# A change to a kernel

A Trainium2 kernel in raw Bass. Each change is traced through the code before it is run; then its result is given, and at the end why.

## The inputs

From the reference program:

~~~python
kernel_name = 'mk_conv_seq_d1_conv_nhwc64_3acdc1'
_drawn_inputs = setup_inputs
def setup_inputs(seed: int = 0):
    np.random.seed(seed)
    _w = jnp.asarray
    def _rec_inputs():
        import jax
        import jax.numpy as jnp
        _gk = jax.random.key(seed)
        x = -0.000125 + 0.9999 * jax.random.normal(jax.random.fold_in(_gk, 1), (8, 128, 512, 64), jnp.float32)
        return x
    x = _rec_inputs()
    def _L0_conv_setup():
        import jax, jax.numpy as jnp
        import numpy as np
        B, C, N, T = (8, 128, 512, 64)
        key = jax.random.key(seed)
        ks = jax.random.split(key, 16)
        s = 0.05
        return {'x': jax.random.normal(ks[0], (B, C, N, T), jnp.float32), 'W_w': jax.random.normal(ks[1], (C, C), jnp.float32) * s, 'W_b': jax.random.normal(ks[2], (C,), jnp.float32) * s, 'conv_w': jax.random.normal(ks[3], (C, C), jnp.float32) * s, 'conv_b': jax.random.normal(ks[4], (C,), jnp.float32) * s, 'theta': jax.random.normal(ks[5], (C, C), jnp.float32) * s, 'memory': jax.random.normal(ks[6], (N, C), jnp.float32) * s, 'a_vec': jax.random.uniform(ks[7], (2 * C, 1), jnp.float32) * s, 'cw': jax.random.normal(ks[8], (N, N), jnp.float32) * s, 'cwa': jax.random.normal(ks[9], (N, N), jnp.float32) * s, 'fc_w': jax.random.normal(ks[10], (1, 2), jnp.float32) * s, 'fc_b': jax.random.normal(ks[11], (1,), jnp.float32) * s, 'emb': jax.random.normal(ks[12], (1, C, N, 1), jnp.float32), 'cheb': jax.random.normal(ks[13], (1, N, N), jnp.float32)}
    _L0_conv_all = _L0_conv_setup()
    _L0_conv_in = {k: v for k, v in _L0_conv_all.items() if k in ('W_w', 'W_b', 'conv_w', 'conv_b', 'theta', 'memory', 'a_vec', 'cw', 'cwa', 'fc_w', 'fc_b', 'emb', 'cheb', )}
    del _L0_conv_all
    return {
        "x": x,
        "L0_conv_W_w": _L0_conv_in["W_w"],
        "L0_conv_W_b": _L0_conv_in["W_b"],
        "L0_conv_conv_w": _L0_conv_in["conv_w"],
        "L0_conv_conv_b": _L0_conv_in["conv_b"],
        "L0_conv_theta": _L0_conv_in["theta"],
        "L0_conv_memory": _L0_conv_in["memory"],
        "L0_conv_a_vec": _L0_conv_in["a_vec"],
        "L0_conv_cw": _L0_conv_in["cw"],
        "L0_conv_cwa": _L0_conv_in["cwa"],
        "L0_conv_fc_w": _L0_conv_in["fc_w"],
        "L0_conv_fc_b": _L0_conv_in["fc_b"],
        "L0_conv_emb": _L0_conv_in["emb"],
        "L0_conv_cheb": _L0_conv_in["cheb"],
    }
def setup_inputs(seed=0):
    import zlib
    import numpy as np
    out = dict(_drawn_inputs(seed))
    spreads = {}
    factors = {'L0_conv_W_w': 7.439,
     'L0_conv_W_b': 4.09,
     'L0_conv_conv_w': 3.678,
     'L0_conv_theta': 3.4,
     'L0_conv_memory': 200.0,
     'L0_conv_a_vec': 8.0,
     'L0_conv_cw': 8.0,
     'L0_conv_cwa': 200.0,
     'L0_conv_fc_w': 200.0,
     'L0_conv_conv_b': 8.0}
    for name, (base, spread) in spreads.items():
        noise = np.random.default_rng([zlib.crc32(name.encode()), seed]).standard_normal(out[name].shape)
        drawn = base * np.exp(spread * noise) if base else spread * noise
        out[name] = jnp.asarray(drawn.astype(out[name].dtype))
    for name, factor in factors.items():
        out[name] = (out[name] * factor).astype(out[name].dtype)
    return out
~~~

## The kernel

This version passes the check below. Parts that the changes do not touch are left out, as marked.

~~~python
from contextlib import ExitStack
import numpy as np
import concourse.bass as bass
from concourse import mybir
F32 = mybir.dt.float32
F32R = mybir.dt.float32r
I32 = mybir.dt.int32
ALU = mybir.AluOpType
ACT = mybir.ActivationFunctionType
AX = mybir.AxisListType
B, C, N, T = 8, 128, 512, 64
P = 128
NT = N // P
KEEP = int(N * 0.8)
SCALE = float(np.float32(1.0) / np.sqrt(np.float32(C)))
BODY = 8
TURNS = T // BODY
LOOP_TURNS = 4
HALF = NT // 2
PAIRS = BODY // 2
POOL_PAIRS = 3
SPAN = PAIRS + POOL_PAIRS
POOL_ADDS = {0: 0, 1: 1, 2: 2, 4: 3, 5: 4, 6: 5}
SEARCHES = 6
BITS = (LOOP_TURNS + 1) * SEARCHES
SLOTS = BITS + SEARCHES
FIRST = BODY - SEARCHES
ENOUGH = 2 * KEEP - 1 - N
ZBUF = 4
BIG = 2.0 * N
CHMIX0, ZSUM0, ZL0, NODE0, SCALED0, ROW0, RELU0, SUMS0 = 2, 2, 1, 4, 2, 2, 1, 1
STEPS = 50
def build(nc, x, w_nat, w_t, w_b, theta_t, conv_t, conv_b, mem_t, a_vec, cw, cwa, fc, emb, bits_f, bits_i, cand0, out):
    with ExitStack() as ctx:
        def sb(name, shape, dt=F32):
            return ctx.enter_context(nc.sbuf_tensor(name, shape, dt))
        def ps(name, shape):
            return ctx.enter_context(nc.psum_tensor(name, shape, F32))
        def sem(name):
            return ctx.enter_context(nc.semaphore(name))
# ... lines 41 to 46 left out
        adj_hi = sb("adj_hi", [P, NT, N], F32R)
        adj_lo = sb("adj_lo", [P, NT, N], F32R)
        prob = sb("prob", [P, NT, N])
        work = sb("work", [P, NT, 2, N])
        cw_sb = sb("cw_sb", [P, NT, N])
        cwa_sb = sb("cwa_sb", [P, NT, N])
        x_hi = sb("x_hi", [P, 2, N], F32R)
        x_lo = sb("x_lo", [P, 2, N], F32R)
        zsum = sb("zsum", [P, NT, P])
        z_hi = sb("z_hi", [P, ZBUF, NT, P], F32R)
        z_lo = sb("z_lo", [P, ZBUF, NT, P], F32R)
        scaled = sb("scaled", [P, 2, N])
        hT = sb("hT", [P, N])
# ... lines 60 to 66 left out
        mixT = sb("mixT", [P, P])
        pT = sb("pT", [P, P])
        p_split = sb("p_split", [P, 2, P], F32R)
        pb_row = sb("pb_row", [P, P])
        wb_sb = sb("wb_sb", [P, 1])
        wb_t = sb("wb_t", [P, 1])
        cb_sb = sb("cb_sb", [P, 1])
# ... lines 74 to 93 left out
        lsum = sb("lsum", [P, NT])
        lrec = sb("lrec", [P, NT])
# ... lines 96 to 98 left out
        ps_mix = [ps(f"ps_mix{i}", [P, 2 * N]) for i in range(2)]
        ps_out = [ps(f"ps_out{i}", [P, N]) for i in range(2)]
# ... lines 101 to 103 left out
        pair_out = [sem(f"pair_out{i}") for i in range(PAIRS)]
        staged_d = [sem(f"staged_d{i}") for i in range(PAIRS)]
        staged_p = [sem(f"staged_p{i}") for i in range(PAIRS)]
        pre = sem("pre")
        pre_sb = sem("pre_sb")
        xh_ready = sem("xh_ready")
        xl_ready = sem("xl_ready")
        chmix_done = sem("chmix_done")
        zpart = sem("zpart")
        zsum_ready = sem("zsum_ready")
        zh_ready = sem("zh_ready")
        zl_ready = sem("zl_ready")
        node_done = sem("node_done")
        scaled_ready = sem("scaled_ready")
        row_done = sem("row_done")
# ... lines 119 to 133 left out
        logit_sum = sem("logit_sum")
        lneg_ready = sem("lneg_ready")
        lexp_done = sem("lexp_done")
        lrec_ready = sem("lrec_ready")
        prob_ready = sem("prob_ready")
        counted = sem("counted")
        missed = sem("missed")
# ... lines 141 to 143 left out
        balanced = sem("balanced")
        masked = sem("masked")
        ahi_ready = sem("ahi_ready")
        alo_dve = sem("alo_dve")
        alo_pool = sem("alo_pool")
        dve_step = sem("dve_step")
        N_CONST = 16 * 15
        MAKE_START = [0, 3, 6, 9]
        MASK_START = [0, 3, BODY, BODY + 3]
        PROJECT_H, PROJECT_WH = BODY + 2, BODY + 4
        def at(start, u, offset):
            return [i for i in range(NT) if start[i] + offset == u]
        def cands(k):
            return k + (1 if isinstance(k, int) and k < SEARCHES else 2)
        block = ctx.enter_context(nc.Block())
        @block.sync
        def _(sp):
            def load_x(g_pair, s):
                sp.dma_start(x_in[:, s, :, :], x_flat[g_pair]).then_inc(pair_in[s], 16)
            x_flat = x.rearrange("b q c k n -> (b q) c k n")
            o_flat = out.rearrange("b q c k n -> (b q) c k n")
            def stream_d(r, turn, s):
                sp.dma_start(stage_d[:, s, :, :], x[r, turn * SPAN + s]).then_inc(staged_d[s], 16)
            def stream_p(r, turn, s):
                sp.dma_start(stage_p[:, s, :, :], x[r, turn * SPAN + (PAIRS + s)]).then_inc(staged_p[s], 16)
            def stream_last(r, s):
                sp.dma_start(stage_p[:, s, :, :], x[r, LOOP_TURNS * SPAN + s]).then_inc(staged_p[s], 16)
            def summed(r, turn, s):
                sp.wait_ge(sums_d, r * (T // 2) + turn * BODY + (2 * s + 2 + SUMS0))
                sp.nop(nofuse=True)
                if s < POOL_PAIRS:
                    sp.wait_ge(sums_p, r * (T // 2) + turn * (2 * POOL_PAIRS) + (2 * s + 2 + SUMS0))
                sp.nop(nofuse=True)
            def next_stream(r, turn, s):
                summed(r, turn, s)
                stream_d(r, turn + 1, s)
                if s < POOL_PAIRS:
                    stream_p(r, turn + 1, s)
            def last_stream(r, s):
                if s < POOL_PAIRS:
                    summed(r, LOOP_TURNS - 1, s)
                stream_last(r, s)
# ... lines 186 to 189 left out
            for dst, src in ((w_sb, w_nat), (wT_sb, w_t), (thT_sb, theta_t), (cvT_sb, conv_t), (memT_sb, mem_t),
                             (emb_sb, emb), (wb_sb, w_b), (cb_sb, conv_b), (a_sb, a_vec), (bitf_sb, bits_f),
                             (biti_sb, bits_i), (cand0_sb, cand0)):
                sp.dma_start(dst[:, :], src).then_inc(consts_in, 16)
            sp.dma_start(fc_sb[:, :], fc.to_broadcast([P, 3])).then_inc(consts_in, 16)
            with sp.Fori(0, LOOP_TURNS - 1) as turn:
                for s in range(PAIRS):
# ... lines 197 to 203 left out
            def move(g_pair, s, last=False):
                sp.wait_ge(row_done, g_pair * 2 + (2 * s + 2 + ROW0))
                sp.dma_start(o_flat[g_pair + s], o_out[:, s, :, :]).then_inc(pair_out[s], 16)
                if not last:
                    load_x(g_pair + (PAIRS + s), s)
            def batch(b, main, sums, last=False):
                g_pair = b * (T // 2)
                r = b + 2
                if sums:
                    sp.wait_ge(sums_d, r * (T // 2) + SUMS0)
                    sp.nop(nofuse=True)
                    sp.wait_ge(sums_p, r * (T // 2) + SUMS0)
                    sp.nop(nofuse=True)
                    for s in range(PAIRS):
                        stream_d(r, 0, s)
                        if s < POOL_PAIRS:
                            stream_p(r, 0, s)
                if main:
                    for k in range(2):
                        for s in range(PAIRS):
                            move(g_pair + k * PAIRS, s)
                if sums or main:
                    with sp.Fori(0, LOOP_TURNS - 1) as turn:
                        for s in range(PAIRS):
                            if main:
                                move(g_pair + turn * PAIRS + 2 * PAIRS, s)
                            if sums:
                                next_stream(r, turn, s)
                for k in (5, 6, 7):
                    for s in range(PAIRS):
                        if main:
                            move(g_pair + k * PAIRS, s, last and k == 7)
                        if sums and k == 5:
                            last_stream(r, s)
# ... lines 238 to 245 left out
        def _(pe):
            pe.sem_inc(chmix_done, CHMIX0)
            pe.sem_inc(node_done, NODE0)
            pe.wait_ge(consts_in, N_CONST)
            nc.tensor.matmul(ps_adj[:, 0, 0:P], thT_sb[:, :], cvT_sb[:, :], start=True, stop=True).then_inc(pre, 1)
            pe.wait_ge(pre_sb, 1)
            nc.tensor.matmul(ps_adj[:, 1, 0:P], w_sb[:, :], mixT[:, :], start=True, stop=True).then_inc(pre, 1)
            pe.wait_ge(pre_sb, 2)
            nc.tensor.matmul(ps_adj[:, 0, 0:P], wb_sb[:, 0:1].to_broadcast([P, P]), mixT[:, :], start=True, stop=True).then_inc(pre, 1)
            pe.wait_ge(pre_sb, 5)
            def project_h(r):
                pe.wait_ge(sums_d, r * (T // 2) + (T // 2 + SUMS0))
                pe.wait_ge(sums_p, r * (T // 2) + (T // 2 + SUMS0))
                pe.wait_ge(relu_done, r * NT + RELU0)
                nc.tensor.matmul(ps_adj[:, 0, :], wT_sb[:, :], xs_d[:, :], start=True, stop=False)
                nc.tensor.matmul(ps_adj[:, 0, :], wT_sb[:, :], xs_p[:, :], start=False, stop=True).then_inc(h_ps, 1)
            def project_wh(r):
                pe.wait_ge(h_sb, r + 1)
                nc.tensor.matmul(ps_adj[:, 1, :], a_sb[:, 1:2].to_broadcast([P, P]), hT[:, :], start=True, stop=True)
                for i in range(NT):
                    last = nc.tensor.matmul(ps_adj[:, 0, i:i + 1], hT[:, i * P:(i + 1) * P], a_sb[:, 0:1], start=True, stop=True)
                last.then_inc(wh_ps, 1)
            def scores(a, i):
                if i == 0:
                    pe.wait_ge(erow_ready, a + 1)
                    pe.wait_ge(wh1_ready, a + 1)
                else:
                    pe.wait_ge(relu_done, a * NT + i + RELU0)
                h_i = hT[:, i * P:(i + 1) * P]
                nc.tensor.matmul(ps_adj[:, 0, :], h_i, memT_sb[:, :], start=True, stop=True)
                nc.tensor.matmul(ps_adj[:, 1, :], h_i, hT[:, :], start=True, stop=True).then_inc(s_done, 1)
            def make(a, u):
                for i in at(MAKE_START, u, 0):
                    scores(a, i)
            def project(r, u):
                if u == PROJECT_H:
                    project_h(r)
                if u == PROJECT_WH:
                    project_wh(r)
            def channel_mix(g, u):
                pe.wait_ge(xl_ready, g + (u + 1))
                pe.wait_ge(zsum_ready, g + (u - 1 + ZSUM0))
                o = ps_mix[u % 2]
                for i in range(NT):
                    c = i * 2 * P
                    nc.tensor.matmul(o[:, c:c + 2 * P], x_hi[:, u % 2, i * P:(i + 1) * P], p_split[:, :, :].rearrange("p s d -> p (s d)"), start=True, stop=False)
                    last = nc.tensor.matmul(o[:, c:c + P], x_lo[:, u % 2, i * P:(i + 1) * P], p_split[:, 0, :], start=False, stop=True)
                last.then_inc(chmix_done, 1)
            def node_mix(b, g, u, first=False):
                pe.wait_ge(zl_ready, g + (u + 1 + ZL0))
                pe.wait_ge(scaled_ready, g + (u - 1 + SCALED0))
                o = ps_out[u % 2][:, :]
                for i in range(NT):
                    if first:
                        if i < NT - 1:
                            pe.wait_ge(alo_dve, b * (NT - 1) + (i + 1))
                        else:
                            pe.wait_ge(alo_pool, b + 1)
                    nc.tensor.matmul(o, z_hi[:, u % ZBUF, i, :], adj_hi[:, i, :], start=i == 0, stop=False)
                    nc.tensor.matmul(o, z_hi[:, u % ZBUF, i, :], adj_lo[:, i, :], start=False, stop=False)
                    last = nc.tensor.matmul(o, z_lo[:, u % ZBUF, i, :], adj_hi[:, i, :], start=False, stop=i == NT - 1)
                last.then_inc(node_done, 1)
            def turn_of(b, g, main, side, k=None, last=False):
                for u in range(BODY):
                    if main and not (last and u >= BODY - 2):
                        channel_mix(g, u + 2)
                    side(u)
                    if main:
                        node_mix(b, g, u, first=k == 0 and u == 0)
            def batch(b, main, adjacency, sums, last=False):
                a, r, g = b + 1, b + 2, b * T
                for k in range(2):
                    turn_of(b, g + k * BODY, main, lambda u: adjacency and make(a, u + k * BODY), k)
                if main:
                    with pe.Fori(0, LOOP_TURNS) as turn:
                        turn_of(b, g + turn * BODY + 2 * BODY, main, lambda u: None)
                for k in range(2):
                    turn_of(b, g + (6 + k) * BODY, main, lambda u: sums and project(r, u + k * BODY), last=last and k == 1)
# ... lines 324 to 333 left out
        def _(act):
            act.wait_ge(pre, 1)
            nc.scalar.copy(mixT[:, :], ps_adj[:, 0, 0:P]).then_inc(pre_sb, 1)
            act.wait_ge(pre, 2)
            nc.scalar.copy(pT[:, :], ps_adj[:, 1, 0:P]).then_inc(pre_sb, 1)
            act.wait_ge(pre_sb, 2)
            nc.scalar.copy(p_split[:, 0, :], pT[:, :]).then_inc(pre_sb, 1)
            nc.scalar.mul(wb_t[:, :], wb_sb[:, :], float(T))
            act.wait_ge(pre, 3)
            nc.scalar.copy(pb_row[:, :], ps_adj[:, 0, 0:P]).then_inc(pre_sb, 1)
            act.sem_inc(relu_done, RELU0)
            act.wait_ge(pre_sb, 5)
            def take_h(r):
                act.wait_ge(h_ps, r + 1)
                nc.scalar.activation(hT[:, :], ps_adj[:, 0, :], ACT.Identity, bias=wb_t[:, 0:1]).then_inc(h_sb, 1)
            def take_e(r):
                act.wait_ge(wh_ps, r + 1)
                nc.scalar.copy(e_row[:, :], ps_adj[:, 1, :]).then_inc(erow_ready, 1)
            def exps(a, i):
                act.wait_ge(smax_ready, a * NT + (i + 1))
                w = work[:, i, :, :]
                nc.scalar.activation(w.rearrange("p s m -> p (s m)"), ps_adj[:, :, :].rearrange("p s m -> p (s m)"), ACT.Relu, scale=SCALE).then_inc(relu_done, 1)
                act.wait_ge(relu_done, a * NT + (i + 1 + RELU0))
                nc.scalar.activation(w[:, 0, :], w[:, 0, :], ACT.Exp, bias=sneg[:, i, 0:1], accum_out=ssum[:, i, 0:1])
                nc.scalar.activation(w[:, 1, :], w[:, 1, :], ACT.Exp, bias=sneg[:, i, 1:2], accum_out=ssum[:, i, 1:2]).then_inc(exp_done, 1)
            def row_exp(a, i):
                act.wait_ge(lneg_ready, a * NT + (i + 1))
                nc.scalar.activation(prob[:, i, :], prob[:, i, :], ACT.Exp, bias=lneg[:, i:i + 1], accum_out=lsum[:, i:i + 1]).then_inc(lexp_done, 1)
            def normalise(a, i):
                act.wait_ge(lrec_ready, a * NT + (i + 1))
                nc.scalar.mul(prob[:, i, :], prob[:, i, :], lrec[:, i:i + 1]).then_inc(prob_ready, 1)
            def make(a, u):
                for i in at(MAKE_START, u, 1):
                    exps(a, i)
                for i in at(MAKE_START, u, 5):
                    row_exp(a, i)
                for i in at(MAKE_START, u, 6):
                    normalise(a, i)
                if u >= BODY + FIRST:
                    search(a, u - BODY - FIRST, range(HALF))
            def search(a, k, tiles):
                act.wait_ge(cand_ready, a * (SLOTS + 2) + cands(k))
                for i in tiles:
                    last = nc.scalar.activation(sign[:, i, :], prob[:, i, :], ACT.Sign, bias=cand[:, i:i + 1].bitcast(F32), accum_out=count[:, i:i + 1])
                last.then_inc(counted, 1)
            def mask(a, r, u, sums):
                for i in at(MASK_START, u, 1):
                    act.wait_ge(kth_ready, a * NT + (i + 1))
                    nc.scalar.activation(sign[:, i, :], prob[:, i, :], ACT.Sign, bias=kth_neg[:, i:i + 1], accum_out=balance[:, i:i + 1]).then_inc(signed, 1)
                    act.wait_ge(signed, a * NT + (i + 1))
                    nc.scalar.activation(work[:, i, 1, :], sign[:, i, :], ACT.Square, accum_out=unequal[:, i:i + 1]).then_inc(balanced, 1)
                if sums and u == PROJECT_H:
                    take_h(r)
                if sums and u == PROJECT_WH:
                    take_e(r)
                if FIRST <= u < BODY:
                    search(a, BITS + u - FIRST, range(HALF, NT))
            def split_adj(b):
                act.wait_ge(node_done, b * T + NODE0)
                for i in range(NT):
                    act.wait_ge(masked, b * NT + (i + 1))
                    nc.scalar.copy(adj_hi[:, i, :], prob[:, i, :]).then_inc(ahi_ready, 1)
            def split_x(g, u, turns):
                if u % 2 == 0:
                    act.wait_ge(pair_in[u // 2 % PAIRS], (turns + u // BODY) * 16 + 16)
                act.wait_ge(chmix_done, g + (u - 1 + CHMIX0))
                nc.scalar.copy(x_hi[:, u % 2, :], x_in[:, u // 2 % PAIRS, u % 2, :]).then_inc(xh_ready, 1)
            def split_z(g, u):
                act.wait_ge(zsum_ready, g + (u + 1 + ZSUM0))
                act.wait_ge(node_done, g + (u + 1 - ZBUF + NODE0))
                nc.scalar.copy(z_hi[:, u % ZBUF, :, :], zsum[:, :, :]).then_inc(zh_ready, 1)
            def turn_of(b, g, turns, main, side, k=None, last=False):
                for u in range(BODY):
                    if main:
                        if not (last and u >= BODY - 1):
                            split_z(g, u + 1)
                        if k == 0 and u == 0:
                            split_adj(b)
                        if not (last and u >= BODY - 3):
                            split_x(g, u + 3, turns)
                    side(u)
            def batch(b, main, adjacency, sums, last=False):
                a, r, g, n = b + 1, b + 2, b * T, b * TURNS
                for k in range(2):
                    turn_of(b, g + k * BODY, n + k, main, lambda u: adjacency and make(a, u + k * BODY), k)
                with act.Fori(0, LOOP_TURNS) as turn:
                    turn_of(b, g + turn * BODY + 2 * BODY, n + turn + 2, main, lambda u: adjacency and u >= FIRST and search(a, turn * SEARCHES + (SEARCHES + u - FIRST), range(NT)))
                for k in range(2):
                    turn_of(b, g + (6 + k) * BODY, n + 6 + k, main, lambda u: adjacency and mask(a, r, u + k * BODY, sums), last=last and k == 1)
            take_h(0)
            take_e(0)
            batch(-1, False, True, True)
            for u in range(2):
                split_x(0, u, 0)
            split_z(0, 0)
            split_x(0, 2, 0)
            with act.Fori(0, B - 2) as b:
                batch(b, True, True, True)
            batch(B - 2, True, True, False)
            batch(B - 1, True, False, False, last=True)
        @block.gpsimd
        def _(pool):
            pool.sem_inc(row_done, ROW0)
# ... lines 437 to 439 left out
            def clear(r):
                if not (isinstance(r, int) and r == 0):
                    pool.wait_ge(h_ps, r)
                    pool.nop(nofuse=True)
                nc.gpsimd.memset(xs_p[:, :], 0.0).then_inc(cleared_p, 1)
            def add(n, slot_half):
                pool.wait_ge(sums_p, n + SUMS0)
                nc.gpsimd.tensor_tensor(xs_p[:, :], xs_p[:, :], stage_p[:, slot_half // 2, slot_half % 2, :], ALU.add).then_inc(sums_p, 1)
            def add_time(r, turn, u):
                if u in POOL_ADDS:
                    j = POOL_ADDS[u]
                    if j == 0:
                        pool.wait_ge(cleared_p, r + 1)
                    if j % 2 == 0:
                        pool.wait_ge(staged_p[j // 2], r * (16 * (LOOP_TURNS + 1)) + turn * 16 + 16)
                    add(r * (T // 2) + turn * (2 * POOL_PAIRS) + j, j)
            def add_last(r, u):
                if u % 2 == 0:
                    fills = LOOP_TURNS + 1 if u // 2 < POOL_PAIRS else 1
                    pool.wait_ge(staged_p[u // 2], r * (16 * fills) + 16 * fills)
                add(r * (T // 2) + (T // 2 - BODY + u), u)
            def make(a, u):
                for i in at(MAKE_START, u, 3):
                    pool.wait_ge(attn_ready, a * NT + (i + 1))
                    w0 = work[:, i, 0, :]
                    nc.gpsimd.tensor_tensor(w0, w0, cwa_sb[:, i, :], ALU.mult).then_inc(weighted, 1)
                    pool.wait_ge(weighted, a * NT + (i + 1))
                    nc.gpsimd.tensor_tensor(prob[:, i, :], prob[:, i, :], w0, ALU.add).then_inc(logit_sum, 1)
            def split_adj(b):
                pool.wait_ge(ahi_ready, b * NT + NT)
                nc.gpsimd.tensor_tensor(adj_lo[:, NT - 1, :], prob[:, NT - 1, :], adj_hi[:, NT - 1, :], ALU.subtract).then_inc(alo_pool, 1)
            def split_x(g, u):
                pool.wait_ge(xh_ready, g + (u + 1))
                nc.gpsimd.tensor_tensor(x_lo[:, u % 2, :], x_in[:, u // 2 % PAIRS, u % 2, :], x_hi[:, u % 2, :], ALU.subtract).then_inc(xl_ready, 1)
            def add_skip(g, u, turns):
                if u % 2 == 0:
                    pool.wait_ge(pair_out[u // 2], turns * 16 + 16)
                pool.wait_ge(scaled_ready, g + (u + 1 + SCALED0))
                nc.gpsimd.tensor_tensor(o_out[:, u // 2, u % 2, :], scaled[:, u % 2, :], x_in[:, u // 2, u % 2, :], ALU.add).then_inc(row_done, 1)
            def turn_of(b, g, turns, main, side, k=None, last=False):
                for u in range(BODY):
                    if main:
                        if k == 0 and u == 0:
                            split_adj(b)
                        if not (last and u >= BODY - 4):
                            split_x(g, u + 4)
                        add_skip(g, u, turns)
                    side(u)
            def batch(b, main, adjacency, sums, last=False):
                a, r, g, n = b + 1, b + 2, b * T, b * TURNS
                if sums:
                    clear(r)
                for k in range(2):
                    turn_of(b, g + k * BODY, n + k, main, lambda u: adjacency and make(a, u + k * BODY), k)
                if main or sums:
                    with pool.Fori(0, LOOP_TURNS) as turn:
                        turn_of(b, g + turn * BODY + 2 * BODY, n + turn + 2, main, lambda u: sums and add_time(r, turn, u))
                for k in range(2):
                    turn_of(b, g + (6 + k) * BODY, n + 6 + k, main, lambda u: sums and k == 0 and add_last(r, u), last=last and k == 1)
# ... lines 499 to 512 left out
        def _(dve):
            V = nc.vector
            dve.sem_inc(zsum_ready, ZSUM0)
            dve.sem_inc(zl_ready, ZL0)
            dve.sem_inc(scaled_ready, SCALED0)
            dve.sem_inc(sums_d, SUMS0)
            V.memset(one[:, :], 1.0).then_inc(dve_step, 1)
            steps = [0]
            def step(instruction):
                steps[0] += 1
                instruction.then_inc(dve_step, 1)
                return steps[0]
            def after(a, n):
                dve.wait_ge(dve_step, a * STEPS + (n + 1))
            def clear(r):
                if not (isinstance(r, int) and r == 0):
                    dve.wait_ge(h_ps, r)
                V.memset(xs_d[:, :], 0.0).then_inc(cleared_d, 1)
            def add_time(r, turn, u):
                if u % 2 == 0:
                    dve.wait_ge(staged_d[u // 2], r * (16 * LOOP_TURNS) + turn * 16 + 16)
                if u == 0:
                    dve.wait_ge(cleared_d, r + 1)
                dve.wait_ge(sums_d, r * (T // 2) + turn * BODY + (u + SUMS0))
                V.tensor_tensor(xs_d[:, :], xs_d[:, :], stage_d[:, u // 2, u % 2, :], ALU.add).then_inc(sums_d, 1)
            def take_wh1(r):
                dve.wait_ge(wh_ps, r + 1)
                V.tensor_copy(wh1[:, :], ps_adj[:, 0, 0:NT]).then_inc(wh1_ready, 1)
            def score_max(a, i):
                dve.wait_ge(s_done, a * NT + (i + 1))
                after(a, step(V.tensor_reduce(smax[:, i, :], ps_adj[:, :, :], AX.X, ALU.max)))
                V.tensor_scalar(sneg[:, i, :], smax[:, i, :], 0.0, -SCALE, ALU.max, ALU.mult).then_inc(smax_ready, 1)
            def attention(a, i, main):
                dve.wait_ge(exp_done, a * NT + (i + 1))
                if i == 0:
                    if main:
                        dve.wait_ge(alo_dve, a * (NT - 1))
                        dve.wait_ge(alo_pool, a)
                    dve.wait_ge(erow_ready, a + 1)
                    dve.wait_ge(wh1_ready, a + 1)
                w0, w1 = work[:, i, 0, :], work[:, i, 1, :]
                n = step(V.reciprocal(coef[:, i, :], ssum[:, i, :]))
                step(V.scalar_tensor_tensor(prob[:, i, :], e_row[:, :], wh1[:, i:i + 1], cw_sb[:, i, :], ALU.add, ALU.mult))
                after(a, n)
                after(a, step(V.tensor_tensor(coef[:, i, :], coef[:, i, :], fc_sb[:, 0:2], ALU.mult)))
                after(a, step(V.tensor_scalar(w1, w1, coef[:, i, 1:2], fc_sb[:, 2:3], ALU.mult, ALU.add)))
                V.scalar_tensor_tensor(w0, w0, coef[:, i, 0:1], w1, ALU.mult, ALU.add).then_inc(attn_ready, 1)
            def row_max(a, i):
                dve.wait_ge(logit_sum, a * NT + (i + 1))
                after(a, step(V.tensor_reduce(lmax[:, i:i + 1], prob[:, i, :], AX.X, ALU.max)))
                V.tensor_scalar(lneg[:, i:i + 1], lmax[:, i:i + 1], -1.0, None, ALU.mult).then_inc(lneg_ready, 1)
            def make(a, u, main):
                for i in at(MAKE_START, u, 0):
                    score_max(a, i)
                for i in at(MAKE_START, u, 2):
                    attention(a, i, main)
                for i in at(MAKE_START, u, 4):
                    row_max(a, i)
                for i in at(MAKE_START, u, 5):
                    dve.wait_ge(lexp_done, a * NT + (i + 1))
                    V.reciprocal(lrec[:, i:i + 1], lsum[:, i:i + 1]).then_inc(lrec_ready, 1)
                if u == BODY + 1:
                    start_search(a, 0)
                if u >= BODY + FIRST:
                    search(a, u - BODY - FIRST, [(0, u - BODY - FIRST)])
                if u == 2 * BODY - 1:
                    start_search(a, 1)
            def start_search(a, half):
                c = slice(half * HALF, half * HALF + HALF)
                dve.wait_ge(prob_ready, a * NT + half * HALF + HALF)
                V.tensor_copy(cand[:, c], cand0_sb[:, c]).then_inc(cand_ready, 1)
            def search(a, k, halves):
                dve.wait_ge(counted, a * SLOTS + k + 1)
                for half, bit in halves:
                    c = slice(half * HALF, half * HALF + HALF)
                    last = V.tensor_scalar(miss[:, c], count[:, c], float(ENOUGH), bitf_sb[:, bass.ds(bit, 1)], ALU.is_lt, ALU.mult)
                last.then_inc(missed, 1)
                dve.wait_ge(missed, a * SLOTS + k + 1)
                for half, bit in halves:
                    c = slice(half * HALF, half * HALF + HALF)
                    last = V.scalar_tensor_tensor(cand[:, c], miss[:, c], biti_sb[:, bass.ds(bit + 1, 1)], cand[:, c], ALU.bitwise_xor, ALU.bitwise_xor)
                last.then_inc(cand_ready, 1)
            def mask(a, r, u, sums):
# ... lines 596 to 600 left out
                for i in at(MASK_START, u, 0):
                    p, w = prob[:, i, :], work[:, i, 0, :]
                    after(a, step(V.scalar_tensor_tensor(w, p, thr[:, i:i + 1], p, ALU.is_lt, ALU.add)))
                    after(a, step(V.tensor_reduce(kth[:, i:i + 1], w, AX.X, ALU.min)))
                    V.tensor_scalar(kth_neg[:, i:i + 1], kth[:, i:i + 1], -1.0, None, ALU.mult).then_inc(kth_ready, 1)
                for i in at(MASK_START, u, 2):
                    w, squares = work[:, i, 0, :], work[:, i, 1, :]
# ... lines 608 to 611 left out
                for i in at(MASK_START, u, 3):
                    p, w = prob[:, i, :], work[:, i, 0, :]
                    after(a, steps[0])
                    after(a, step(V.scalar_tensor_tensor(w, sign[:, i, :], BIG, w, ALU.mult, ALU.add)))
                    V.scalar_tensor_tensor(p, w, ties_neg[:, i:i + 1], p, ALU.is_ge, ALU.mult).then_inc(masked, 1)
                if FIRST <= u < BODY:
                    search(a, BITS + u - FIRST, [(1, BITS - SEARCHES + u - FIRST)])
                if sums and u == PROJECT_WH:
                    take_wh1(r)
            def split_adj(b):
                for i in range(NT - 1):
                    dve.wait_ge(ahi_ready, b * NT + (i + 1))
                    V.tensor_tensor(adj_lo[:, i, :], prob[:, i, :], adj_hi[:, i, :], ALU.subtract).then_inc(alo_dve, 1)
            def sum_z(g, u):
                v = ps_mix[u % 2][:, :].rearrange("p (i s d) -> p i s d", i=NT, s=2)
                dve.wait_ge(chmix_done, g + (u + 1 + CHMIX0))
                dve.wait_ge(zl_ready, g + (u + ZL0))
                V.tensor_tensor(zsum[:, :, :], v[:, :, 1, :], pb_row[:, :].rearrange("p (o d) -> p o d", o=1).to_broadcast([P, NT, P]), ALU.add).then_inc(zpart, 1)
                dve.wait_ge(zpart, g + (u + 1))
                V.tensor_tensor(zsum[:, :, :], v[:, :, 0, :], zsum[:, :, :], ALU.add).then_inc(zsum_ready, 1)
            def split_z(g, u):
                dve.wait_ge(zh_ready, g + (u + 1))
                V.tensor_tensor(z_lo[:, u % ZBUF, :, :], zsum[:, :, :], z_hi[:, u % ZBUF, :, :], ALU.subtract).then_inc(zl_ready, 1)
            def scale_out(g, u):
                dve.wait_ge(node_done, g + (u + 1 + NODE0))
                dve.wait_ge(row_done, g + (u - 1 + ROW0))
                V.scalar_tensor_tensor(scaled[:, u % 2, :], ps_out[u % 2][:, :], cb_sb[:, 0:1], emb_sb[:, :], ALU.add, ALU.mult).then_inc(scaled_ready, 1)
            def turn_of(b, g, main, side, k=None, last=False):
                for u in range(BODY):
                    z = main and not (last and u >= BODY - 2)
                    if main and k == 0 and u == 0:
                        split_adj(b)
                    if z:
                        sum_z(g, u + 2)
                    side(u)
                    if z:
                        split_z(g, u + 2)
                    if main:
                        scale_out(g, u)
            def batch(b, main, adjacency, sums, last=False):
                a, r, g = b + 1, b + 2, b * T
                steps[0] = 0
                if sums:
                    clear(r)
                for k in range(2):
                    turn_of(b, g + k * BODY, main, lambda u: adjacency and make(a, u + k * BODY, main), k)
                with dve.Fori(0, LOOP_TURNS) as turn:
                    def side(u):
                        if sums:
                            add_time(r, turn, u)
                        if adjacency and u >= FIRST:
                            first, second = turn * SEARCHES + (SEARCHES + u - FIRST), turn * SEARCHES + (u - FIRST)
                            search(a, first, [(0, first), (1, second)])
                    turn_of(b, g + turn * BODY + 2 * BODY, main, side)
                for k in range(2):
                    turn_of(b, g + (6 + k) * BODY, main, lambda u: adjacency and mask(a, r, u + k * BODY, sums), last=last and k == 1)
                assert steps[0] == (STEPS if adjacency else 0), steps
            clear(0)
            with dve.Fori(0, LOOP_TURNS) as turn:
                for u in range(BODY):
                    add_time(0, turn, u)
            dve.wait_ge(pre_sb, 4)
            V.tensor_tensor(p_split[:, 1, :], pT[:, :], p_split[:, 0, :], ALU.subtract).then_inc(pre_sb, 1)
            take_wh1(0)
            batch(-1, False, True, True)
            for u in range(2):
                sum_z(0, u)
# ... lines 679 to 683 left out
def kernel(**inputs):
# ... lines 685 to 689 left out
    data = [
# ... lines 691 to 703 left out
        ("bits_f", np.tile(pow2.astype(np.float32), (P, 1))),
        ("bits_i", np.tile(pow2.astype(np.int32), (P, 1))),
# ... lines 706 to 709 left out
    for name, w in data:
        w = np.ascontiguousarray(w)
        arrays[name + "_dram"] = w
        args.append(nc.dram_tensor(name + "_dram", w.shape, mybir.dt.from_np(w.dtype), kind="ExternalInput").ap())
    out = nc.dram_tensor("out_dram", (B, T // 2, C, 2, N), F32, kind="ExternalOutput").ap()
# ... lines 715 to 719 left out
~~~

## The check

Each version is built for the chip and then run in the instruction-level simulator with its race detector on. The run must end, and the outputs must be finite and agree with the reference within bounds. A version can fail by a data race, a semaphore race, a deadlock, NaN or inf, wrong values, a read of memory that it has not written, or a refusal by the build. The simulator fills memory that was never written with NaN and refuses most reads of bytes that still belong to an earlier tile. The race detector takes semaphore waits and drains, with what follows from them, as order. Queue order serves between TensorE's matmuls and transposes, except in the row-tile case below; on another engine it does not order a compute instruction's write after an earlier compute instruction's read, whatever the distance. It also counts as data races, when nothing orders them, two engines on one PSUM bank and 32-partition quadrant, reads included; two matmuls from different row tiles of one tiling mode into one bank and quadrant; and two Pool instructions in which different Q7 cores both read or both write the same 16 partitions, the cores being counted from each operand's start partition. A wait on an engine's compute instruction covers its earlier compute instructions. Most reads of SBUF or PSUM bytes last written under another tensor's name are refused, padding included.

## Change 1, to the kernel above

~~~diff
--- before.py
+++ after.py
@@ -28,8 +28,9 @@
 ENOUGH = 2 * KEEP - 1 - N
 ZBUF = 4
 BIG = 2.0 * N
+Q = 32
 CHMIX0, ZSUM0, ZL0, NODE0, SCALED0, ROW0, RELU0, SUMS0 = 2, 2, 1, 4, 2, 2, 1, 1
-STEPS = 50
+STEPS = 54
 def build(nc, x, w_nat, w_t, w_b, theta_t, conv_t, conv_b, mem_t, a_vec, cw, cwa, fc, emb, bits_f, bits_i, cand0, out):
     with ExitStack() as ctx:
         def sb(name, shape, dt=F32):
@@ -52,6 +53,7 @@
         cwa_sb = sb("cwa_sb", [P, NT, N])
         x_hi = sb("x_hi", [P, 2, N], F32R)
         x_lo = sb("x_lo", [P, 2, N], F32R)
+        zpart = sb("zpart", [P, NT, P])
         zsum = sb("zsum", [P, NT, P])
         z_hi = sb("z_hi", [P, ZBUF, NT, P], F32R)
         z_lo = sb("z_lo", [P, ZBUF, NT, P], F32R)
@@ -67,6 +69,10 @@
         mixT = sb("mixT", [P, P])
         pT = sb("pT", [P, P])
         p_split = sb("p_split", [P, 2, P], F32R)
+        chosen = sb("chosen", [P, 3 * Q])
+        chosen_r = sb("chosen_r", [P, 3 * Q], F32R)
+        pb_parts = sb("pb_parts", [3 * Q, P], F32R)
+        colsum = sb("colsum", [3 * Q, N], F32R)
         pb_row = sb("pb_row", [P, P])
         wb_sb = sb("wb_sb", [P, 1])
         wb_t = sb("wb_t", [P, 1])
@@ -104,12 +110,16 @@
         pair_out = [sem(f"pair_out{i}") for i in range(PAIRS)]
         staged_d = [sem(f"staged_d{i}") for i in range(PAIRS)]
         staged_p = [sem(f"staged_p{i}") for i in range(PAIRS)]
+        chosen_set = sem("chosen_set")
         pre = sem("pre")
         pre_sb = sem("pre_sb")
         xh_ready = sem("xh_ready")
         xl_ready = sem("xl_ready")
         chmix_done = sem("chmix_done")
-        zpart = sem("zpart")
+        part_ready = sem("part_ready")
+        colsum_done = sem("colsum_done")
+        colsum_hi = sem("colsum_hi")
+        colsum_split = sem("colsum_split")
         zsum_ready = sem("zsum_ready")
         zh_ready = sem("zh_ready")
         zl_ready = sem("zl_ready")
@@ -134,7 +144,6 @@
         logit_sum = sem("logit_sum")
         lneg_ready = sem("lneg_ready")
         lexp_done = sem("lexp_done")
-        lrec_ready = sem("lrec_ready")
         prob_ready = sem("prob_ready")
         counted = sem("counted")
         missed = sem("missed")
@@ -144,11 +153,10 @@
         balanced = sem("balanced")
         masked = sem("masked")
         ahi_ready = sem("ahi_ready")
-        alo_dve = sem("alo_dve")
-        alo_pool = sem("alo_pool")
+        alo_ready = sem("alo_ready")
         dve_step = sem("dve_step")
         N_CONST = 16 * 15
-        MAKE_START = [0, 3, 6, 9]
+        MAKE_START = [0, 2, 5, 8]
         MASK_START = [0, 3, BODY, BODY + 3]
         PROJECT_H, PROJECT_WH = BODY + 2, BODY + 4
         def at(start, u, offset):
@@ -252,7 +260,8 @@
             nc.tensor.matmul(ps_adj[:, 1, 0:P], w_sb[:, :], mixT[:, :], start=True, stop=True).then_inc(pre, 1)
             pe.wait_ge(pre_sb, 2)
             nc.tensor.matmul(ps_adj[:, 0, 0:P], wb_sb[:, 0:1].to_broadcast([P, P]), mixT[:, :], start=True, stop=True).then_inc(pre, 1)
-            pe.wait_ge(pre_sb, 5)
+            pe.wait_ge(pre_sb, 7)
+            pe.wait_ge(chosen_set, 3)
             def project_h(r):
                 pe.wait_ge(sums_d, r * (T // 2) + (T // 2 + SUMS0))
                 pe.wait_ge(sums_p, r * (T // 2) + (T // 2 + SUMS0))
@@ -295,23 +304,35 @@
                 pe.wait_ge(zl_ready, g + (u + 1 + ZL0))
                 pe.wait_ge(scaled_ready, g + (u - 1 + SCALED0))
                 o = ps_out[u % 2][:, :]
+                sums = ps_out[1][0:3 * Q, :]
+                if first:
+                    pe.wait_ge(scaled_ready, g + SCALED0)
                 for i in range(NT):
                     if first:
-                        if i < NT - 1:
-                            pe.wait_ge(alo_dve, b * (NT - 1) + (i + 1))
-                        else:
-                            pe.wait_ge(alo_pool, b + 1)
+                        pe.wait_ge(alo_ready, b * NT + (i + 1))
+                        nc.tensor.matmul(sums, chosen_r[:, :], adj_hi[:, i, :], start=i == 0, stop=False)
+                        last = nc.tensor.matmul(sums, chosen_r[:, :], adj_lo[:, i, :], start=False, stop=i == NT - 1)
+                        if i == NT - 1:
+                            last.then_inc(colsum_done, 1)
                     nc.tensor.matmul(o, z_hi[:, u % ZBUF, i, :], adj_hi[:, i, :], start=i == 0, stop=False)
                     nc.tensor.matmul(o, z_hi[:, u % ZBUF, i, :], adj_lo[:, i, :], start=False, stop=False)
-                    last = nc.tensor.matmul(o, z_lo[:, u % ZBUF, i, :], adj_hi[:, i, :], start=False, stop=i == NT - 1)
-                last.then_inc(node_done, 1)
+                    nc.tensor.matmul(o, z_lo[:, u % ZBUF, i, :], adj_hi[:, i, :], start=False, stop=False)
+            def add_bias(b, u, first):
+                if first:
+                    pe.wait_ge(colsum_split, b + 1)
+                nc.tensor.matmul(ps_out[u % 2][:, :], pb_parts[:, :], colsum[:, :], start=False, stop=True).then_inc(node_done, 1)
             def turn_of(b, g, main, side, k=None, last=False):
                 for u in range(BODY):
+                    first = k == 0 and u == 0
+                    if main and first:
+                        node_mix(b, g, u, first=True)
                     if main and not (last and u >= BODY - 2):
                         channel_mix(g, u + 2)
                     side(u)
+                    if main and not first:
+                        node_mix(b, g, u)
                     if main:
-                        node_mix(b, g, u, first=k == 0 and u == 0)
+                        add_bias(b, u, first)
             def batch(b, main, adjacency, sums, last=False):
                 a, r, g = b + 1, b + 2, b * T
                 for k in range(2):
@@ -341,8 +362,10 @@
             nc.scalar.mul(wb_t[:, :], wb_sb[:, :], float(T))
             act.wait_ge(pre, 3)
             nc.scalar.copy(pb_row[:, :], ps_adj[:, 0, 0:P]).then_inc(pre_sb, 1)
+            act.wait_ge(pre_sb, 4)
+            nc.scalar.copy(pb_parts[:, :], pb_row[0:3 * Q, :]).then_inc(pre_sb, 1)
             act.sem_inc(relu_done, RELU0)
-            act.wait_ge(pre_sb, 5)
+            act.wait_ge(pre_sb, 7)
             def take_h(r):
                 act.wait_ge(h_ps, r + 1)
                 nc.scalar.activation(hT[:, :], ps_adj[:, 0, :], ACT.Identity, bias=wb_t[:, 0:1]).then_inc(h_sb, 1)
@@ -359,16 +382,11 @@
             def row_exp(a, i):
                 act.wait_ge(lneg_ready, a * NT + (i + 1))
                 nc.scalar.activation(prob[:, i, :], prob[:, i, :], ACT.Exp, bias=lneg[:, i:i + 1], accum_out=lsum[:, i:i + 1]).then_inc(lexp_done, 1)
-            def normalise(a, i):
-                act.wait_ge(lrec_ready, a * NT + (i + 1))
-                nc.scalar.mul(prob[:, i, :], prob[:, i, :], lrec[:, i:i + 1]).then_inc(prob_ready, 1)
             def make(a, u):
-                for i in at(MAKE_START, u, 1):
+                for i in at(MAKE_START, u, 2):
                     exps(a, i)
-                for i in at(MAKE_START, u, 5):
+                for i in at(MAKE_START, u, 6):
                     row_exp(a, i)
-                for i in at(MAKE_START, u, 6):
-                    normalise(a, i)
                 if u >= BODY + FIRST:
                     search(a, u - BODY - FIRST, range(HALF))
             def search(a, k, tiles):
@@ -382,9 +400,9 @@
                     nc.scalar.activation(sign[:, i, :], prob[:, i, :], ACT.Sign, bias=kth_neg[:, i:i + 1], accum_out=balance[:, i:i + 1]).then_inc(signed, 1)
                     act.wait_ge(signed, a * NT + (i + 1))
                     nc.scalar.activation(work[:, i, 1, :], sign[:, i, :], ACT.Square, accum_out=unequal[:, i:i + 1]).then_inc(balanced, 1)
-                if sums and u == PROJECT_H:
+                if sums and u == PROJECT_H + 1:
                     take_h(r)
-                if sums and u == PROJECT_WH:
+                if sums and u == PROJECT_WH + 1:
                     take_e(r)
                 if FIRST <= u < BODY:
                     search(a, BITS + u - FIRST, range(HALF, NT))
@@ -393,11 +411,19 @@
                 for i in range(NT):
                     act.wait_ge(masked, b * NT + (i + 1))
                     nc.scalar.copy(adj_hi[:, i, :], prob[:, i, :]).then_inc(ahi_ready, 1)
+            def take_colsum(b):
+                act.wait_ge(colsum_done, b + 1)
+                nc.scalar.copy(colsum[:, :], ps_out[1][0:3 * Q, :]).then_inc(colsum_hi, 1)
             def split_x(g, u, turns):
                 if u % 2 == 0:
                     act.wait_ge(pair_in[u // 2 % PAIRS], (turns + u // BODY) * 16 + 16)
                 act.wait_ge(chmix_done, g + (u - 1 + CHMIX0))
                 nc.scalar.copy(x_hi[:, u % 2, :], x_in[:, u // 2 % PAIRS, u % 2, :]).then_inc(xh_ready, 1)
+            def take_part(g, u):
+                v = ps_mix[u % 2][:, :].rearrange("p (i s d) -> p i s d", i=NT, s=2)
+                act.wait_ge(chmix_done, g + (u + 1 + CHMIX0))
+                act.wait_ge(zsum_ready, g + (u + ZSUM0))
+                nc.scalar.copy(zpart[:, :, :], v[:, :, 1, :]).then_inc(part_ready, 1)
             def split_z(g, u):
                 act.wait_ge(zsum_ready, g + (u + 1 + ZSUM0))
                 act.wait_ge(node_done, g + (u + 1 - ZBUF + NODE0))
@@ -411,7 +437,11 @@
                             split_adj(b)
                         if not (last and u >= BODY - 3):
                             split_x(g, u + 3, turns)
+                        if k == 0 and u == 0:
+                            take_colsum(b)
                     side(u)
+                    if main and not (last and u >= BODY - 2):
+                        take_part(g, u + 2)
             def batch(b, main, adjacency, sums, last=False):
                 a, r, g, n = b + 1, b + 2, b * T, b * TURNS
                 for k in range(2):
@@ -425,8 +455,10 @@
             batch(-1, False, True, True)
             for u in range(2):
                 split_x(0, u, 0)
+            take_part(0, 0)
             split_z(0, 0)
             split_x(0, 2, 0)
+            take_part(0, 1)
             with act.Fori(0, B - 2) as b:
                 batch(b, True, True, True)
             batch(B - 2, True, True, False)
@@ -465,9 +497,6 @@
                     nc.gpsimd.tensor_tensor(w0, w0, cwa_sb[:, i, :], ALU.mult).then_inc(weighted, 1)
                     pool.wait_ge(weighted, a * NT + (i + 1))
                     nc.gpsimd.tensor_tensor(prob[:, i, :], prob[:, i, :], w0, ALU.add).then_inc(logit_sum, 1)
-            def split_adj(b):
-                pool.wait_ge(ahi_ready, b * NT + NT)
-                nc.gpsimd.tensor_tensor(adj_lo[:, NT - 1, :], prob[:, NT - 1, :], adj_hi[:, NT - 1, :], ALU.subtract).then_inc(alo_pool, 1)
             def split_x(g, u):
                 pool.wait_ge(xh_ready, g + (u + 1))
                 nc.gpsimd.tensor_tensor(x_lo[:, u % 2, :], x_in[:, u // 2 % PAIRS, u % 2, :], x_hi[:, u % 2, :], ALU.subtract).then_inc(xl_ready, 1)
@@ -479,8 +508,6 @@
             def turn_of(b, g, turns, main, side, k=None, last=False):
                 for u in range(BODY):
                     if main:
-                        if k == 0 and u == 0:
-                            split_adj(b)
                         if not (last and u >= BODY - 4):
                             split_x(g, u + 4)
                         add_skip(g, u, turns)
@@ -516,6 +543,11 @@
             dve.sem_inc(zl_ready, ZL0)
             dve.sem_inc(scaled_ready, SCALED0)
             dve.sem_inc(sums_d, SUMS0)
+            V.memset(chosen[:, :], 0.0).then_inc(chosen_set, 1)
+            dve.wait_ge(chosen_set, 1)
+            V.memset(chosen[:, :].rearrange("p (r q) -> p r q", q=Q)[:, :, 0:1], 1.0).then_inc(chosen_set, 1)
+            dve.wait_ge(chosen_set, 2)
+            V.tensor_copy(chosen_r[:, :], chosen[:, :]).then_inc(chosen_set, 1)
             V.memset(one[:, :], 1.0).then_inc(dve_step, 1)
             steps = [0]
             def step(instruction):
@@ -546,8 +578,7 @@
                 dve.wait_ge(exp_done, a * NT + (i + 1))
                 if i == 0:
                     if main:
-                        dve.wait_ge(alo_dve, a * (NT - 1))
-                        dve.wait_ge(alo_pool, a)
+                        dve.wait_ge(alo_ready, a * NT)
                     dve.wait_ge(erow_ready, a + 1)
                     dve.wait_ge(wh1_ready, a + 1)
                 w0, w1 = work[:, i, 0, :], work[:, i, 1, :]
@@ -561,16 +592,19 @@
                 dve.wait_ge(logit_sum, a * NT + (i + 1))
                 after(a, step(V.tensor_reduce(lmax[:, i:i + 1], prob[:, i, :], AX.X, ALU.max)))
                 V.tensor_scalar(lneg[:, i:i + 1], lmax[:, i:i + 1], -1.0, None, ALU.mult).then_inc(lneg_ready, 1)
+            def normalise(a, i):
+                dve.wait_ge(lexp_done, a * NT + (i + 1))
+                after(a, step(V.reciprocal(lrec[:, i:i + 1], lsum[:, i:i + 1])))
+                V.tensor_scalar(prob[:, i, :], prob[:, i, :], lrec[:, i:i + 1], None, ALU.mult).then_inc(prob_ready, 1)
             def make(a, u, main):
-                for i in at(MAKE_START, u, 0):
+                for i in at(MAKE_START, u, 1):
                     score_max(a, i)
-                for i in at(MAKE_START, u, 2):
+                for i in at(MAKE_START, u, 3):
                     attention(a, i, main)
-                for i in at(MAKE_START, u, 4):
+                for i in at(MAKE_START, u, 5):
                     row_max(a, i)
-                for i in at(MAKE_START, u, 5):
-                    dve.wait_ge(lexp_done, a * NT + (i + 1))
-                    V.reciprocal(lrec[:, i:i + 1], lsum[:, i:i + 1]).then_inc(lrec_ready, 1)
+                for i in at(MAKE_START, u, 7):
+                    normalise(a, i)
                 if u == BODY + 1:
                     start_search(a, 0)
                 if u >= BODY + FIRST:
@@ -616,19 +650,21 @@
                     V.scalar_tensor_tensor(p, w, ties_neg[:, i:i + 1], p, ALU.is_ge, ALU.mult).then_inc(masked, 1)
                 if FIRST <= u < BODY:
                     search(a, BITS + u - FIRST, [(1, BITS - SEARCHES + u - FIRST)])
-                if sums and u == PROJECT_WH:
+                if sums and u == PROJECT_WH + 1:
                     take_wh1(r)
             def split_adj(b):
-                for i in range(NT - 1):
+                for i in range(NT):
                     dve.wait_ge(ahi_ready, b * NT + (i + 1))
-                    V.tensor_tensor(adj_lo[:, i, :], prob[:, i, :], adj_hi[:, i, :], ALU.subtract).then_inc(alo_dve, 1)
+                    V.tensor_tensor(adj_lo[:, i, :], prob[:, i, :], adj_hi[:, i, :], ALU.subtract).then_inc(alo_ready, 1)
+            def split_colsum(b):
+                dve.wait_ge(colsum_hi, b + 1)
+                low = slice(Q, 2 * Q)
+                V.tensor_tensor(colsum[low, :], ps_out[1][low, :], colsum[low, :], ALU.subtract).then_inc(colsum_split, 1)
             def sum_z(g, u):
                 v = ps_mix[u % 2][:, :].rearrange("p (i s d) -> p i s d", i=NT, s=2)
-                dve.wait_ge(chmix_done, g + (u + 1 + CHMIX0))
+                dve.wait_ge(part_ready, g + (u + 1))
                 dve.wait_ge(zl_ready, g + (u + ZL0))
-                V.tensor_tensor(zsum[:, :, :], v[:, :, 1, :], pb_row[:, :].rearrange("p (o d) -> p o d", o=1).to_broadcast([P, NT, P]), ALU.add).then_inc(zpart, 1)
-                dve.wait_ge(zpart, g + (u + 1))
-                V.tensor_tensor(zsum[:, :, :], v[:, :, 0, :], zsum[:, :, :], ALU.add).then_inc(zsum_ready, 1)
+                V.tensor_tensor(zsum[:, :, :], v[:, :, 0, :], zpart[:, :, :], ALU.add).then_inc(zsum_ready, 1)
             def split_z(g, u):
                 dve.wait_ge(zh_ready, g + (u + 1))
                 V.tensor_tensor(z_lo[:, u % ZBUF, :, :], zsum[:, :, :], z_hi[:, u % ZBUF, :, :], ALU.subtract).then_inc(zl_ready, 1)
@@ -643,6 +679,8 @@
                         split_adj(b)
                     if z:
                         sum_z(g, u + 2)
+                    if main and k == 0 and u == 0:
+                        split_colsum(b)
                     side(u)
                     if z:
                         split_z(g, u + 2)
@@ -670,8 +708,10 @@
             with dve.Fori(0, LOOP_TURNS) as turn:
                 for u in range(BODY):
                     add_time(0, turn, u)
-            dve.wait_ge(pre_sb, 4)
+            dve.wait_ge(pre_sb, 5)
             V.tensor_tensor(p_split[:, 1, :], pT[:, :], p_split[:, 0, :], ALU.subtract).then_inc(pre_sb, 1)
+            low = slice(2 * Q, 3 * Q)
+            V.tensor_tensor(pb_parts[low, :], pb_row[low, :], pb_parts[low, :], ALU.subtract).then_inc(pre_sb, 1)
             take_wh1(0)
             batch(-1, False, True, True)
             for u in range(2):
~~~

### Trace

1. Hunks in order.
- Constants: `Q = 32`; `STEPS` 50 to 54.
- SBUF: `zpart` [P,4,128], `chosen`/`chosen_r` [P,96], `pb_parts` [96,128] and `colsum` [96,512] are new.
- Semaphores: `chosen_set`, `part_ready`, `colsum_done`, `colsum_hi`, `colsum_split`, `alo_ready` in; semaphore `zpart`, `lrec_ready`, `alo_dve`, `alo_pool` out.
- `MAKE_START` becomes [0,2,5,8].
- PE: waits `pre_sb` 7 and `chosen_set` 3; column sums go into `ps_out[1][0:96]`; `add_bias` closes each group; the first node mix moves ahead of `channel_mix`.
- ACT: writes `pb_parts`; `normalise` goes; offsets become 2 and 6; `take_h`/`take_e` move one step later; `take_colsum` and `take_part` are new.
- Pool: `split_adj` goes.
- DVE: builds `chosen`; `normalise` arrives; offsets become 1, 3, 5, 7; `split_adj` takes four tiles; `split_colsum` is new; `sum_z` is one add; low part of `pb_parts`.

2. Setup counts. ACT takes `pre_sb` to 4 with `pb_row`, waits 4, then writes `pb_parts` (5). DVE waits 5 and makes 6 and 7. PE and ACT wait 7. Each threshold has one ordered set of increments. `chosen_set` runs 1, 2, 3 on DVE with a wait between dependent writes, and PE waits 3.

3. Is the bias algebra right? Before, z carried pb[d] on every node, which adds pb[d] times the sum over m of adj[m,n]. `chosen` has ones at columns 0, 32, 64, so those three rows hold the sum and the others are exactly zero. Row 0 of `colsum` is hi; row 32 is sum minus hi through `low = slice(Q, 2 * Q)`; row 64 is hi. `pb_parts` is hi, hi, then lo in 64 to 95. The product is hi·hi + lo·hi + hi·lo. `pb_row` is equal on all partitions, because its stationary operand is `wb_sb` broadcast. The values agree.

4. Operands. The low slices start at partitions 64 and 32 with 32 rows, both inputs in the same quadrant. `split_colsum` has one PSUM input. Both operands of each new matmul are F32R and written as F32R. Output is 512 fp32, one bank. K is 96 from partition 0. Every row of `colsum` and `pb_parts` is written under its own name by the ACT copies before any read.

5. Can the sums group harm another group? The Trainium skill's PSUM page says that a starting matmul clears written-bits over its own bank and quadrants. Sums use `ps_out[1]`, node 0 uses `ps_out[0]`. The former reader of `ps_out[1]` is `scale_out` of the previous node 63; `pe.wait_ge(scaled_ready, g + SCALED0)` requires all g scalings. ACT reads after `colsum_done`, DVE after `colsum_hi`, and PE waits `colsum_split` in `add_bias` before node 1 writes that bank. No two engines overlap there.

6. `colsum` reuse across batches. ACT writes after `colsum_done` b+1, which follows on PE every bias matmul of the previous batch. That PE stream also waited for the previous `colsum_split`, so DVE's old read is covered.

7. `zpart` reuse. `take_part(u)` waits `zsum_ready` g+u+2, so sums 0..u-1 are finished. `sum_z(u)` waits `part_ready` g+u+1. Its removed `chmix_done` wait is covered since ACT waited on it. `channel_mix(u)` waits for sum u-2, after both readers of that `ps_mix`. `zl_ready` still guards `zsum`. The start, `take_part(0, 0)`, needs chmix 3 and zsum 2, both reachable.

8. Does the new dependence close a cycle? DVE's `sum_z(u+2)` now waits for ACT after ACT's side(u), so ACT's side(u) must rely only on DVE steps before u. `exps` at 2 needs `score_max` at 1; `row_exp` at 6 needs `row_max` at 5; mask at offset 1 needs kth at 0. `search(k)` needs the candidate from the preceding DVE step: k=0 at u=10 needs `start_search` at 9; k=5 at 15 needs 6, reached at 14; k=6 needs 8, reached at 15. Old offsets kept relu on ACT a step after PE; the shifted ones hold the rule.

9. Other sides. `take_h` at 11 needs PE at 10, `project_wh` at 12 needs `h_sb` from 11, and `take_e` and `take_wh1` at 13 need PE at 12. PE `scores(1)` at u=2 waits relu 0 from ACT at 2, whose smax is from DVE 1; up to that relu, ACT at 2 needs chmix from PE 1 at most. That closes. Pool's work at 3 needs ACT's start of 4 for `split_x(7)`, while DVE needs its `logit_sum` only at 5.

10. First step of a batch, u=0. ACT: `split_z(1)`, `split_adj`, `split_x(3)` (chmix 0 and 1 done), `take_colsum`, `take_part(2)`. PE: first node mix needs `zl_ready` g+2 (from the previous turn) and `alo_ready`; then `channel_mix(2)`, scores, bias. DVE: `split_adj`, `sum_z(2)`, `split_colsum`. If PE had put `channel_mix` after the bias, `sum_z(2)` would block `split_colsum`; here `channel_mix(g, u + 2)` precedes `add_bias`. No cycle. In the last turn, `take_part`, `channel_mix` and `sum_z` share the limit u < 6.

11. DVE `normalise`: tiles finish at 7, 9, 12, 15. `start_search(a, 0)` at 9 and `(a, 1)` at 15 stand after `normalise` in the same `make`, waiting `prob_ready` 2 and 4. The added `step` per tile gives 50+4=54, matching the assertion. The reciprocal is followed by `after`, so `lrec` is not read stale. ACT reads the new `prob` behind `cand_ready`.

12. Removed waits. Pool no longer reads `prob` or `adj_hi`, so `alo_pool` has no duty. DVE's `alo_ready` a·NT equals all four subtractions of batch b=a-1, and each followed `ahi_ready`, so ACT's read of `prob` is covered too. `adj_hi` is rewritten only after `node_done` b·T+4, now raised by `add_bias`, later than all its readers.

13. Space grows by 2048+384+384+512+2048 = 5376 bytes a partition. The full total cannot be formed, as declarations are left out; the printed tensors and the visible streams are far from 208 KiB. The DVE prologue lines after `sum_z(0, u)` and the start of `mask` are left out too.

14. Weighing. No failing schedule was found. The riskiest new access is ACT's and DVE's reading of `ps_out[1]` ahead of node 1, closed by `pe.wait_ge(colsum_split, b + 1)`; the riskiest order is ACT's `take_part` after its side work, closed by the shifted offsets. The version is expected to pass, with residual doubt on unseen lines.

Verdict before the run: it passes the check (chance of passing: 88 in 100).

### Result

The version passed the check.

## Why change 1 passed

A near version deadlocked:

~~~text
DeadlockException: Deadlock detected!
simulate(): machine quiescent with 18 timeline(s) still parked — deadlock:
  Core 0: PL waits for ACT, ACT waits for PE, PE waits for PL.
  The program has branches, so an instruction said to be still to come may never run.
  Core 0: PL is stuck at I-6412 (TensorTensor, kernel.py:506): xh_ready (Sem120) is 3 and must be >= 4. ACT I-4687 (TensorCopy, kernel.py:424) would add 1, but comes 1 instruction after I-4685, where ACT is stuck; 116 more instructions would add to it.
~~~

From that version to this one (the hunks that bear on the fault; 2 others are left out):

~~~diff
--- before.py
+++ after.py
@@ -311,8 +310,5 @@
                 for i in range(NT):
                     if first:
-                        if i < NT - 1:
-                            pe.wait_ge(alo_dve, b * (NT - 1) + (i + 1))
-                        else:
-                            pe.wait_ge(alo_pool, b + 1)
+                        pe.wait_ge(alo_ready, b * NT + (i + 1))
                         nc.tensor.matmul(sums, chosen_r[:, :], adj_hi[:, i, :], start=i == 0, stop=False)
                         last = nc.tensor.matmul(sums, chosen_r[:, :], adj_lo[:, i, :], start=False, stop=i == NT - 1)
@@ -416,4 +412,5 @@
                     act.wait_ge(masked, b * NT + (i + 1))
                     nc.scalar.copy(adj_hi[:, i, :], prob[:, i, :]).then_inc(ahi_ready, 1)
+            def take_colsum(b):
                 act.wait_ge(colsum_done, b + 1)
                 nc.scalar.copy(colsum[:, :], ps_out[1][0:3 * Q, :]).then_inc(colsum_hi, 1)
@@ -441,4 +438,6 @@
                         if not (last and u >= BODY - 3):
                             split_x(g, u + 3, turns)
+                        if k == 0 and u == 0:
+                            take_colsum(b)
                     side(u)
                     if main and not (last and u >= BODY - 2):
@@ -499,7 +498,4 @@
                     pool.wait_ge(weighted, a * NT + (i + 1))
                     nc.gpsimd.tensor_tensor(prob[:, i, :], prob[:, i, :], w0, ALU.add).then_inc(logit_sum, 1)
-            def split_adj(b):
-                pool.wait_ge(ahi_ready, b * NT + NT)
-                nc.gpsimd.tensor_tensor(adj_lo[:, NT - 1, :], prob[:, NT - 1, :], adj_hi[:, NT - 1, :], ALU.subtract).then_inc(alo_pool, 1)
             def split_x(g, u):
                 pool.wait_ge(xh_ready, g + (u + 1))
@@ -513,6 +509,4 @@
                 for u in range(BODY):
                     if main:
-                        if k == 0 and u == 0:
-                            split_adj(b)
                         if not (last and u >= BODY - 4):
                             split_x(g, u + 4)
@@ -661,7 +654,7 @@
                     take_wh1(r)
             def split_adj(b):
-                for i in range(NT - 1):
+                for i in range(NT):
                     dve.wait_ge(ahi_ready, b * NT + (i + 1))
-                    V.tensor_tensor(adj_lo[:, i, :], prob[:, i, :], adj_hi[:, i, :], ALU.subtract).then_inc(alo_dve, 1)
+                    V.tensor_tensor(adj_lo[:, i, :], prob[:, i, :], adj_hi[:, i, :], ALU.subtract).then_inc(alo_ready, 1)
             def split_colsum(b):
                 dve.wait_ge(colsum_hi, b + 1)
~~~

The change makes ACT take the column sums at u = 0, so ACT depends on PE's first node mix, which needs all four `adj_lo` tiles. It could most easily have broken there.

The near version kept `act.wait_ge(colsum_done, b + 1)` inside `split_adj`, ahead of `split_x(g, u + 3, turns)`. It also left tile 3 to Pool behind `alo_pool`. Its message has Pool at a TensorTensor with `xh_ready` 3, needing 4. That is likely Pool's `split_x` for x 3, issued before its `split_adj(0)`. ACT I-4687, which would add the 4, comes after I-4685, likely the colsum copy. So Pool waits for ACT's x 3, ACT for `colsum_done`, and PE for `alo_pool` from Pool.

Here `take_colsum(b)` follows `split_x(g, u + 3, turns)`. ACT's x 3 needs only `chmix_done` 4, that is mixes 0 and 1. DVE also makes all four tiles with `.then_inc(alo_ready, 1)` before `sum_z`, waiting only for `ahi_ready`. By the code either edit alone breaks this cycle (not run). The rule comes from the code and the message: an in-order queue must not wait on work that needs its own later instruction.

On a chip. No chip run of this version is shown, and a pass in the simulator leaves that open.

The trace in hindsight. The forecast was right. Step 10 decided it: it orders `split_x(3)` before `take_colsum` and takes `alo_ready` from DVE, but it never follows the Pool edge that the near version deadlocked on. Step 14 names `take_part` as the riskiest order instead.

Step 12, "Pool no longer reads `prob` or `adj_hi`": false for `prob`. Pool's `make` still reads and writes `prob[:, i, :]`; only the read in `split_adj` went.

Step 4, "K is 96 from partition 0": true of the bias matmul only. The column-sum matmuls contract 128 partitions, since `chosen_r` is [P, 96].

Step 13's space judgement rested partly on left-out declarations; the pass settles that doubt and the one about the unseen DVE lines for the simulator.

To carry over. When a change makes an engine wait on another engine's result inside an unrolled step, list what that result needs on every engine, and check that none of them first needs an instruction queued behind the new wait, including work issued one step or a prologue ahead.
